# A change to a kernel

A Trainium2 kernel in Tile for eight cores. Each change is traced through the code before it is run; then its result is given, and at the end why.

## The inputs

From the reference program:

~~~python
kernel_name = 'mk_decoder_preln_d1_seqx_r8_b842ea'
~~~

The reference program's inputs, by name, type and shape, before any split over the cores:

~~~text
x: bfloat16 [8, 128, 512]
ctx_4096: bfloat16 [8, 128, 512]
mask_BxSxS2_ff0: bfloat16 [8, 128, 128]
L0_attn_w1: bfloat16 [512, 512]
L0_attn_w2: bfloat16 [512, 512]
L0_attn_b2: bfloat16 [512]
L0_attn_sparse_mask: bfloat16 [512, 512]
L0_xattn_wq: bfloat16 [512, 4096]
L0_xattn_wk: bfloat16 [512, 1024]
L0_xattn_wv: bfloat16 [512, 1024]
L0_xattn_wo: bfloat16 [4096, 512]
L0_ffn_w1q: bfloat16 [1376, 128]
L0_ffn_a1: bfloat16 [2, 512]
L0_ffn_b1: bfloat16 [1376, 2]
L0_ffn_w3q: bfloat16 [1376, 128]
L0_ffn_a3: bfloat16 [2, 512]
L0_ffn_b3: bfloat16 [1376, 2]
L0_ffn_w2q: bfloat16 [512, 344]
L0_ffn_a2: bfloat16 [2, 1376]
L0_ffn_b2: bfloat16 [512, 2]
~~~

## The kernel

This version passes the check below.

~~~python
import numpy as np
import ml_dtypes
from concourse import mybir
from concourse.libnrt import PhysicalAddress
from concourse.replica_groups import get_dma_mask_from_physical, logical_to_physical_core_id
BF = mybir.dt.bfloat16
F32 = mybir.dt.float32
ACT = mybir.ActivationFunctionType
OP = mybir.AluOpType
AX = mybir.AxisListType
ET = mybir.EngineType
EPS = 1e-5
def input_shard_spec():
    ax = ("core_a", "core_b", "hbm")
    return {
        "x": (ax, None, None),
        "ctx_4096": (ax, None, None),
        "mask_BxSxS2_ff0": (ax, None, None),
        "L0_attn_w1": (None, "hbm"),
        "L0_attn_w2": (("core_a", "core_b"), None),
        "L0_attn_sparse_mask": ("hbm", ("core_a", "core_b")),
    }
def _tables():
    d, seq = 128, 128
    inv = 1.0 / 10000.0 ** (np.arange(0, d, 2, dtype=np.float64) / d)
    ang = np.arange(seq, dtype=np.float64)[:, None] * inv[None, :]
    cos = np.concatenate([np.cos(ang), np.cos(ang)], -1).T
    sin = np.concatenate([np.sin(ang), np.sin(ang)], -1).T
    sgn = np.where(np.arange(d) < 64, 1.0, -1.0)[:, None]
    s = 1.0 / np.sqrt(128.0)
    tabs = [cos, sin, cos * s, -sgn * sin * s, sgn * cos * s, sin * s]
    return np.concatenate(tabs, 1).astype(np.float32).astype(ml_dtypes.bfloat16)
def kernel(tc, ins, outs):
    nc = tc.nc
    out = outs[0]
    ropec = nc.inline_tensor(_tables(), name="rope_consts")
    identc = nc.inline_tensor(np.eye(128, dtype=np.float32).astype(ml_dtypes.bfloat16), name="ident_const")
    sync = mybir.DependencyInfo(mybir.DependencyClass.Sync, mybir.DependencyReason.DATA)
    with (
        tc.sbuf_pool(name="w", bufs=1) as wp,
        tc.sbuf_pool(name="grp", bufs=3) as gp,
        tc.sbuf_pool(name="kk", bufs=2) as kp,
        tc.psum_pool(name="psq", bufs=2) as psq,
        tc.psum_pool(name="pss", bufs=2) as pss,
        tc.psum_pool(name="pst", bufs=2) as pst,
        tc.psum_pool(name="pso", bufs=1) as pso,
        tc.psum_pool(name="psacc", bufs=1) as psacc,
        tc.manual_schedule(engines={ET.PE, ET.Activation, ET.DVE, ET.Pool, ET.SP}),
    ):
        def mm(o, l, r, start, stop):
            nc.tensor.matmul(o, lhsT=l, rhs=r, start=start, stop=stop)
        def T(shape, name, dt=BF):
            return wp.tile(shape, dt, name=name)
        identt = T([128, 128], "identt")
        ident = identt[:]
        cst = T([128, 6, 128], "cst")
        w1 = T([128, 4, 256], "w1")
        w2 = T([128, 512], "w2")
        msk = T([128, 2, 128], "msk")
        x = T([128, 512], "x")
        ctx = T([128, 512], "ctx")
        b2a = T([1, 512], "b2a")
        am = T([128, 128], "am")
        wk = [T([128, 4, 512], f"wk{i}") for i in range(2)]
        wv = [T([128, 4, 512], f"wv{i}") for i in range(2)]
        wq = [T([128, 4, 512], f"wq{g}") for g in range(8)]
        wo = [T([128, 4, 512], f"wo{g}") for g in range(8)]
        w1n = T([86, 4, 512], "w1n")
        w3n = T([86, 4, 512], "w3n")
        w2n = T([128, 4, 344], "w2n")
        a13 = T([128, 512], "a13")
        a2n = T([64, 4, 384], "a2n")
        b1f = T([1, 2752], "b1f")
        b3f = T([1, 2752], "b3f")
        b2f = T([1, 1024], "b2f")
        wqr = ins["L0_xattn_wq"].rearrange("(c p) n -> p c n", p=128)
        wor = ins["L0_xattn_wo"].rearrange("(h p) n -> p h n", p=128)
        wkr = ins["L0_xattn_wk"].rearrange("(c p) n -> p c n", p=128)
        ld = nc.sync.dma_start
        ld(out=w2[:], in_=ins["L0_attn_w2"][:, :])
        ld(out=ident, in_=identc[:, :])
        ld(out=w1[:], in_=ins["L0_attn_w1"].rearrange("(c p) s -> p c s", p=128))
        ld(out=msk[:], in_=ins["L0_attn_sparse_mask"].rearrange("(c p) t -> p c t", p=128))
        ld(out=x[:], in_=ins["x"].rearrange("o s d -> (o s) d"))
        ld(out=ctx[:], in_=ins["ctx_4096"].rearrange("o s d -> (o s) d"))
        ld(out=b2a[:], in_=ins["L0_attn_b2"].rearrange("(o d) -> o d", o=1))
        ld(out=wk[0][:], in_=wkr[:, :, :512])
        zero = T([128, 512], "zero")
        nc.vector.memset(zero[:], 0.0)
        ones = T([1, 128], "ones")
        nc.vector.memset(ones[:], 1.0)
        epst = T([128, 1], "epst", F32)
        nc.vector.memset(epst[:], EPS)
        every = T([128, 8, 256], "every")
        mine = T([128, 256], "mine")
        full = T([128, 2, 8, 256], "full")
        nc.gpsimd.memset(full[:], 0.0)
        w1T = T([128, 4, 384], "w1T")
        w3T = T([128, 4, 384], "w3T")
        w2qT = T([128, 3, 512], "w2qT")
        bT = T([128, 4, 384], "bT")
        bT3 = T([128, 4, 384], "bT3")
        b2T = T([64, 512], "b2T")
        nc.gpsimd.memset(a13[:], 0.0)
        nc.gpsimd.memset(a2n[:], 0.0)
        nc.gpsimd.memset(w1T[:, :, 344:], 0.0)
        nc.gpsimd.memset(w3T[:, :, 344:], 0.0)
        nc.gpsimd.memset(w2qT[:, 2, :], 0.0)
        nc.gpsimd.memset(b2T[:], 0.0)
        nc.gpsimd.memset(bT[:], 0.0)
        def warm(n, cols=512):
            pw = pso.tile([128, 512], F32, name="po")
            for _ in range(n):
                mm(pw[:, :cols], zero[:, :128], zero[:, :cols], True, True)
        nc.scalar.preload_act_table_set('natural_log_exp_and_others')
        warm(5)
        def ln_scale(mv, tag):
            lv = T([128, 1], f"lv{tag}", F32)
            rs = T([128, 1], f"rs{tag}", F32)
            nc.scalar.activation(lv[:], mv[:, 1:2], ACT.Ln, bias=epst[:])
            nc.scalar.activation(rs[:], lv[:], ACT.Exp, scale=-0.5)
            return rs
        def ln_apply(dst, src, mv, rs):
            nc.vector.tensor_scalar(dst, src, mv[:, 0:1], rs[:], op0=OP.subtract, op1=OP.mult)
        def transpose4(src):
            p = pst.tile([128, 4, 128], BF, name="pt")
            for c in range(4):
                nc.tensor.transpose(p[:, c, :], src[:, c * 128:(c + 1) * 128], ident)
            return p
        def bc(i, n=4):
            return cst[:, i:i + 1, :].to_broadcast([128, n, 128])
        pt = transpose4(w2)
        w2T = T([128, 4, 128], "w2T")
        nc.vector.tensor_copy(w2T[:], pt[:])
        warm(2, 256)
        sta = T([128, 6], "sta", F32)
        mva = T([128, 2], "mva", F32)
        nc.vector.bn_stats(sta[:], x[:])
        pa = pss.tile([128, 512], F32, name="ps")
        for i in range(2):
            for c in range(4):
                mm(pa[:, i * 128:(i + 1) * 128], w1[:, c, i * 128:(i + 1) * 128], w2T[:, c, :], c == 0, c == 3)
        mine_i = nc.vector.tensor_mul(mine[:], pa[:, :256], msk[:].rearrange("p c t -> p (c t)"))
        def ldw(out, in_):
            i = nc.sync.dma_start(out=out, in_=in_)
            tc.add_manual_dep(i.ins, mine_i.ins.name, sync, reason="bulk loads queue behind the exchange")
        def ldq(g):
            ldw(wq[g][:], wqr[:, :, g * 512:(g + 1) * 512])
        def ldo(g):
            ldw(wo[g][:], wor[:, g * 4:(g + 1) * 4, :])
        with tc.collective(replica_groups=[list(range(8))], shared_outs=[every[:]], sems=1) as cc:
            (recv,) = cc.sems
            inc = cc.remote_dma_broadcast_einops(every[:], mine[:], remote_sem=recv, repeat="R p f -> S p R f")
            cc.wait_inc(recv, inc, acquire=[every[:]])
        wvr = ins["L0_xattn_wv"].rearrange("(c p) n -> p c n", p=128)
        ldw(cst[:], ropec[:, :].rearrange("p (a b) -> p a b", a=6))
        ldw(wk[1][:], wkr[:, :, 512:])
        ldq(0)
        ldw(wv[0][:], wvr[:, :, :512])
        ldq(1)
        ldw(am[:], ins["mask_BxSxS2_ff0"].rearrange("o s d -> (o s) d"))
        ldq(2)
        ldw(wv[1][:], wvr[:, :, 512:])
        ldw(w1n[:], ins["L0_ffn_w1q"].rearrange("(c q k) d -> q c (k d)", c=4, k=4))
        ldq(3)
        ldo(0)
        ldq(4)
        ldw(w3n[:], ins["L0_ffn_w3q"].rearrange("(c q k) d -> q c (k d)", c=4, k=4))
        ldo(1)
        ldq(5)
        for i, nm in enumerate(("L0_ffn_a1", "L0_ffn_a3")):
            ldw(a13[64 * i:64 * i + 64:32, :], ins[nm][:, :])
        ldw(a2n[0:64:32, :, :344], ins["L0_ffn_a2"].rearrange("r (c q) -> r c q", c=4))
        ldw(b1f[:], ins["L0_ffn_b1"].rearrange("(o h) r -> o (h r)", o=1))
        ldw(b3f[:], ins["L0_ffn_b3"].rearrange("(o h) r -> o (h r)", o=1))
        ldw(b2f[:], ins["L0_ffn_b2"].rearrange("(o h) r -> o (h r)", o=1))
        ldo(2)
        ldq(6)
        ldw(w2n[:], ins["L0_ffn_w2q"].rearrange("(c p) j -> p c j", p=128))
        ldo(3)
        ldq(7)
        for g in range(4, 8):
            ldo(g)
        kr = T([128, 8, 128], "kr")
        kr2 = T([128, 8, 128], "kr2")
        def kproj(t):
            pk = psq.tile([128, 4, 128], F32, name="pq")
            for j in range(4):
                for c in range(4):
                    mm(pk[:, j, :], wk[t][:, c, j * 128:(j + 1) * 128], ctxT[:, c, :], c == 0, c == 3)
            return pk
        def krope(t, ks, kw, which):
            dst, a, b = ((kr, 2, 3), (kr2, 5, 4))[which]
            m1 = kp.tile([128, 4, 128], BF, name="m1")
            m2 = kp.tile([128, 4, 128], BF, name="m2")
            return (
                lambda e: e.tensor_mul(m1[:], ks[:], bc(a)),
                lambda e: e.tensor_mul(m2[:], kw[:], bc(b)),
                lambda e: e.tensor_add(dst[:, 4 * t:4 * t + 4, :], m1[:], m2[:]),
            )
        nc.vector.bn_aggr(mva[:], sta[:])
        rsa = ln_scale(mva, "a")
        pc = transpose4(ctx)
        ctxT = T([128, 4, 128], "ctxT")
        nc.scalar.copy(ctxT[:], pc[:])
        nc.scalar.preload_act_table_set('gelu_and_others')
        xn = T([128, 512], "xn")
        ln_apply(xn[:], x[:], mva, rsa)
        px = transpose4(xn)
        xnT = T([128, 4, 128], "xnT")
        nc.vector.tensor_copy(xnT[:], px[:])
        pk0 = kproj(0)
        ks0 = kp.tile([128, 4, 128], BF, name="ks")
        kw0 = kp.tile([128, 4, 128], BF, name="kw")
        nc.scalar.copy(ks0[:], pk0[:])
        k0a = krope(0, ks0, kw0, 0)
        k0b = krope(0, ks0, kw0, 1)
        ev = every[:].rearrange("p (q h) (i t) -> p h i q t", h=2, i=2)
        ge = T([128, 512], "ge", F32)
        x1 = T([128, 512], "x1", F32)
        py = []
        for s in range(2):
            p = pss.tile([128, 2, 128], F32, name="ps")
            py.append(p)
            mm(p[:].rearrange("p q t -> p (q t)"), ones[:], b2a[:, s * 256:s * 256 + 256], True, False)
        for s in range(2):
            p = py[s]
            for h in range(2):
                for i in range(2):
                    mm(p[:], xnT[:, 2 * h + i, :], ev[:, h, i, 2 * s:2 * s + 2], False, h == 1 and i == 1)
            nc.scalar.activation(ge[:, s * 256:s * 256 + 256], p[:].rearrange("p q t -> p (q t)"), ACT.Gelu)
        nc.scalar.preload_act_table_set('natural_log_exp_and_others')
        k0b[0](nc.gpsimd)
        stb = T([128, 2, 6], "stb", F32)
        mvb = T([128, 2], "mvb", F32)
        k0a[0](nc.vector)
        for s in range(2):
            sl = slice(s * 256, s * 256 + 256)
            nc.vector.tensor_add(x1[:, sl], ge[:, sl], x[:, sl])
            nc.vector.bn_stats(stb[:, s, :], x1[:, sl])
        nc.vector.bn_aggr(mvb[:], stb[:].rearrange("p a b -> p (a b)"))
        rsb = ln_scale(mvb, "b")
        nc.scalar.copy(kw0[0:64], pk0[64:128])
        nc.scalar.copy(kw0[64:128], pk0[0:64])
        xn1 = T([128, 512], "xn1")
        warm(3)
        pk1 = kproj(1)
        xT = T([128, 4, 128], "xT")
        px1 = pst.tile([128, 4, 128], BF, name="pt")
        for s in range(2):
            sl = slice(s * 256, s * 256 + 256)
            ln_apply(xn1[:, sl], x1[:, sl], mvb, rsb)
        warm(2)
        for c in range(4):
            nc.tensor.transpose(px1[:, c, :], xn1[:, c * 128:(c + 1) * 128], ident)
        nc.vector.tensor_copy(xT[:], px1[:])
        k0a[1](nc.vector)
        k0a[2](nc.vector)
        for f in k0b[1:]:
            f(nc.gpsimd)
        ks1 = kp.tile([128, 4, 128], BF, name="ks")
        kw1 = kp.tile([128, 4, 128], BF, name="kw")
        nc.scalar.copy(ks1[:], pk1[:])
        nc.scalar.copy(kw1[0:64], pk1[64:128])
        nc.scalar.copy(kw1[64:128], pk1[0:64])
        k1 = [*krope(1, ks1, kw1, 0), *krope(1, ks1, kw1, 1)]
        S = {}
        v = T([128, 1024], "v")
        pacc = psacc.tile([128, 512], F32, name="pacc")
        def A(g):
            pq = psq.tile([128, 4, 128], F32, name="pq")
            for j in range(4):
                for c in range(4):
                    mm(pq[:, j, :], wq[g][:, c, j * 128:(j + 1) * 128], xT[:, c, :], c == 0, c == 3)
            q = gp.tile([128, 4, 128], BF, name="q")
            nc.scalar.copy(q[:], pq[:])
            S[g, "q"] = q
            S[g, "t"] = [gp.tile([128, 4, 128], BF, name=f"t{i + 1}") for i in range(2)]
        def R(g, i):
            nc.vector.tensor_mul(S[g, "t"][i][:], S[g, "q"][:], bc(i))
        def B(g):
            t1, t2 = S[g, "t"]
            ps = pss.tile([128, 4, 128], F32, name="ps")
            mm(ps[:], ident, am[:].rearrange("p (o k) -> p o k", o=1).to_broadcast([128, 4, 128]), True, False)
            for j in range(4):
                mm(ps[:, j, :], t1[:, j, :], kr[:, g, :], False, False)
                mm(ps[:, j, :], t2[:, j, :], kr2[:, g, :], False, j == 3)
            S[g, "s"] = ps
        def X(g):
            nm = gp.tile([128, 4], F32, name="nm")
            nc.vector.tensor_reduce(nm[:], S[g, "s"][:], axis=AX.X, op=OP.max, negate=True)
            S[g, "nm"] = nm
        def E(g):
            ps, nm = S[g, "s"], S[g, "nm"]
            p = gp.tile([128, 4, 128], BF, name="p")
            rs = gp.tile([128, 4], F32, name="rs")
            for j in range(4):
                nc.scalar.activation(p[:, j, :], ps[:, j, :], ACT.Exp, bias=nm[:, j:j + 1], accum_out=rs[:, j:j + 1])
            S[g, "p"] = p, rs
        def N(g, halves=1, eng=None):
            p, rs = S[g, "p"]
            rr = gp.tile([128, 4], F32, name="rr")
            pn = gp.tile([128, 4, 128], BF, name="pn")
            n = 4 // halves
            for h in range(halves):
                js = slice(h * n, h * n + n)
                nc.vector.reciprocal(rr[:, js], rs[:, js])
                (eng or nc.gpsimd).tensor_mul(
                    pn[:, js, :], p[:, js, :],
                    rr[:, js].rearrange("p (j o) -> p j o", o=1).to_broadcast([128, n, 128]))
            S[g, "pn"] = pn
        def C(g):
            pn = S[g, "pn"]
            pp = pst.tile([128, 4, 128], BF, name="pt")
            for j in range(4):
                nc.tensor.transpose(pp[:, j, :], pn[:, j, :], ident)
            S[g, "pp"] = pp
        def P(g):
            pT = gp.tile([128, 4, 128], BF, name="pT")
            nc.vector.tensor_copy(pT[:], S[g, "pp"][:])
            S[g, "pT"] = pT
        def D(g):
            po = pso.tile([128, 4, 128], F32, name="po")
            mm(po[:], v[:, g * 128:(g + 1) * 128], S[g, "pT"][:], True, True)
            oT = gp.tile([128, 4, 128], BF, name="oT")
            nc.scalar.copy(oT[:], po[:])
            S[g, "oT"] = oT
        def O(g):
            for j in range(4):
                mm(pacc[:], S[g, "oT"][:, j, :], wo[g][:, j, :], g == 0 and j == 0, g == 6 and j == 3)
        def vproj(t):
            pv = psq.tile([128, 512], F32, name="pq")
            for c in range(4):
                mm(pv[:], ctxT[:, c, :], wv[t][:, c, :], c == 0, c == 3)
            nc.vector.tensor_copy(v[:, t * 512:(t + 1) * 512], pv[:])
        def w13(src, dst, h):
            p = pst.tile([128, 2, 4, 86], BF, name="pt")
            for c in range(2):
                for k in range(4):
                    nc.tensor.transpose(p[:, c, k, :], src[:, 2 * h + c, k * 128:(k + 1) * 128], identt[:86, :86])
            nc.vector.tensor_copy(dst[:, 2 * h:2 * h + 2, :344].rearrange("p c (q k) -> p c k q", k=4), p[:])
        def w2t(js):
            p = pst.tile([128, len(js), 4, 128], BF, name="pt")
            n = 128 if js[0] < 2 else 88
            for i, j in enumerate(js):
                for c in range(4):
                    nc.tensor.transpose(p[:n, i, c, :], w2n[:, c, j * 128:j * 128 + n], ident)
            nc.vector.tensor_copy(w2qT[:n, js[0]:js[-1] + 1, :], p[:n].rearrange("p j c o -> p j (c o)"))
        aT = T([128, 4, 128], "aT")
        a2T = T([128, 12, 64], "a2T")
        def at():
            p = transpose4(a13)
            nc.vector.tensor_copy(aT[:], p[:])
        def a2t():
            p = pst.tile([128, 12, 64], BF, name="pt")
            for i in range(12):
                ci, j = divmod(i, 3)
                nc.tensor.transpose(p[:, i, :], a2n[:, ci, j * 128:(j + 1) * 128], identt[:64, :64])
            nc.vector.tensor_copy(a2T[:], p[:])
        def lora_b(k):
            src, dst, base = ((b1f, bT, 0), (b3f, bT3, 64))[k]
            for r in range(2):
                nc.gpsimd.tensor_copy(dst[base + 32 * r:base + 32 * r + 1, :, :344], src[:].rearrange("o (c q r) -> o r c q", r=2, c=4)[:, r])
        prep = {2: lambda: w13(w1n, w1T, 0), 3: lambda: w13(w1n, w1T, 1), 4: lambda: w13(w3n, w3T, 0),
                5: lambda: w13(w3n, w3T, 1), 6: lambda: w2t([0, 1]), 7: a2t}
        A(0)
        R(0, 0)
        R(0, 1)
        vproj(0)
        k1[0](nc.gpsimd)
        for g in range(8):
            if g >= 2:
                P(g - 2)
            if g >= 1:
                N(g - 1)
            if g + 1 < 8:
                A(g + 1)
            if g >= 2:
                D(g - 2)
            if g + 1 < 8:
                R(g + 1, 0)
            B(g)
            X(g)
            E(g)
            if g + 1 < 8:
                R(g + 1, 1)
            if g in prep:
                prep[g]()
            if g == 1:
                vproj(1)
            if g >= 3:
                O(g - 3)
            if g >= 1:
                C(g - 1)
            if g < 3:
                for f in k1[2 * g + 1:2 * g + 3]:
                    f(nc.gpsimd)
            if g == 3:
                nc.gpsimd.memset(bT3[:], 0.0)
            if g in (4, 5):
                lora_b(g - 4)
            if g == 6:
                for r in range(2):
                    nc.gpsimd.tensor_copy(b2T[32 * r:32 * r + 1, :], b2f[:].rearrange("o (q r) -> o r q", r=2)[:, r])
        P(6)
        at()
        O(5)
        D(6)
        w2t([2])
        p, rs = S[7, "p"]
        rr = gp.tile([128, 4], F32, name="rr")
        pn = gp.tile([128, 4, 128], BF, name="pn")
        pT = gp.tile([128, 4, 128], BF, name="pT")
        oT = gp.tile([128, 4, 128], BF, name="oT")
        hs = [slice(0, 2), slice(2, 4)]
        for js in hs:
            nc.vector.reciprocal(rr[:, js], rs[:, js])
            nc.vector.tensor_mul(pn[:, js, :], p[:, js, :], rr[:, js].rearrange("p (j o) -> p j o", o=1).to_broadcast([128, 2, 128]))
        pps = []
        for js in hs:
            pp = pst.tile([128, 2, 128], BF, name="pt")
            for j in range(2):
                nc.tensor.transpose(pp[:, j, :], pn[:, js.start + j, :], ident)
            pps.append(pp)
        for js, pp in zip(hs, pps):
            nc.vector.tensor_copy(pT[:, js, :], pp[:])
        O(6)
        for js, cp in zip(hs, (nc.scalar.copy, nc.vector.tensor_copy)):
            po = psq.tile([128, 2, 128], F32, name="pq")
            mm(po[:], v[:, 7 * 128:], pT[:, js, :], True, True)
            cp(oT[:, js, :], po[:])
        S[7, "oT"] = oT
        x2a = T([128, 512], "x2a", F32)
        nc.vector.tensor_add(x2a[:], pacc[:], x1[:])
        x2 = T([128, 512], "x2", F32)
        stc = T([128, 2, 6], "stc", F32)
        mvc = T([128, 2], "mvc", F32)
        for s in range(2):
            sl = slice(s * 256, s * 256 + 256)
            p7 = pss.tile([128, 256], F32, name="ps")
            for j in range(4):
                mm(p7[:], S[7, "oT"][:, j, :], wo[7][:, j, sl], j == 0, j == 3)
            nc.vector.tensor_add(x2[:, sl], p7[:], x2a[:, sl])
            nc.vector.bn_stats(stc[:, s, :], x2[:, sl])
        nc.vector.bn_aggr(mvc[:], stc[:].rearrange("p a b -> p (a b)"))
        rsc = ln_scale(mvc, "c")
        nc.scalar.preload_act_table_set('silu_and_others')
        warm(7)
        xc = xn
        nc.vector.tensor_scalar(xc[:], x2[:], mvc[:, 0:1], None, op0=OP.subtract)
        rsD = T([128, 128], "rsD")
        nc.vector.tensor_scalar(rsD[:], ident, rsc[:], None, op0=OP.mult)
        pf = psq.tile([128, 128], F32, name="pq")
        for c in range(4):
            mm(pf[:], xc[:, c * 128:(c + 1) * 128], rsD[:], c == 0, c == 3)
        yf = T([128, 128], "yf")
        nc.vector.tensor_copy(yf[:], pf[:])
        p = psq.tile([128, 4, 128], F32, name="pq")
        for c in range(4):
            mm(p[:, c, :], xc[:, c * 128:(c + 1) * 128], rsD[:], c == 0, c == 3)
        yT = T([128, 4, 128], "yT")
        nc.scalar.copy(yT[:], p[:])
        gT = T([128, 4, 3, 128], "gT")
        G = {}
        def base(c):
            pg = psq.tile([128, 3, 128], F32, name="pq")
            pup = pss.tile([128, 3, 128], F32, name="ps")
            G[c] = pg, pup
            for dst, wt in ((pg, w1T), (pup, w3T)):
                for j in range(3):
                    mm(dst[:, j, :], wt[:, c, j * 128:(j + 1) * 128], yf[:], j == 0, False)
        def lora(c):
            pg, pup = G[c]
            for dst, bt in ((pg, bT), (pup, bT3)):
                for j in range(3):
                    mm(dst[:, j, :], bt[:, c, j * 128:(j + 1) * 128], u[:], False, j == 2)
            sg = kp.tile([128, 3, 128], BF, name="sg")
            nc.scalar.activation(sg[:], pg[:], ACT.Silu)
            nc.vector.tensor_mul(gT[:, c], sg[:], pup[:])
        base(0)
        base(1)
        pu = pso.tile([128, 128], F32, name="po")
        for c in range(4):
            mm(pu[:], aT[:, c, :], yT[:, c, :], c == 0, c == 3)
        u = T([128, 128], "u")
        nc.vector.tensor_scalar(u[:], pu[:], 0.5, None, op0=OP.mult)
        lora(0)
        lora(1)
        g1 = T([128, 3, 128], "g1")
        gf = T([128, 3, 128], "gf")
        nc.vector.tensor_add(g1[:], gT[:, 0], gT[:, 1])
        pvv = pso.tile([64, 128], F32, name="po")
        def lora2(c):
            for j in range(3):
                mm(pvv[:], a2T[:, c * 3 + j, :], gT[:, c, j, :], c == 0 and j == 0, c == 3 and j == 2)
        base(2)
        lora(2)
        nc.vector.tensor_add(gf[:], g1[:], gT[:, 2])
        base(3)
        lora(3)
        lora2(0)
        lora2(1)
        lora2(2)
        pz = [psacc.tile([128, 512], F32, name="pacc"), pst.tile([128, 256], F32, name="pt")]
        for s in range(2):
            for j in range(3):
                mm(pz[s][:, :256], gf[:, j, :], w2qT[:, j, s * 256:s * 256 + 256], j == 0, False)
        lora2(3)
        vv = T([64, 128], "vv")
        nc.scalar.mul(vv[:], pvv[:], 0.5)
        z = T([128, 512], "z")
        for s in range(2):
            sl = slice(s * 256, s * 256 + 256)
            for j in range(3):
                mm(pz[s][:, :256], gT[:, 3, j, :], w2qT[:, j, sl], False, False)
            mm(pz[s][:, :256], vv[:], b2T[:, sl], False, True)
            nc.vector.tensor_add(z[:, sl], pz[s][:, :256], x2[:, sl])
        with tc.collective(replica_groups=[list(range(8))], shared_outs=[full[:]], sems=2) as cc:
            for arm in tc.SwitchCoreId([ET.Pool], n=128):
                rank = arm.logical % 8
                dst = logical_to_physical_core_id(arm.logical - rank)
                mask = get_dma_mask_from_physical(arm.pa.phys, dst)
                to = PhysicalAddress.from_phys(dst)
                if rank == 0:
                    cc.wait_entry_barrier(synchronizes=[full[:]])
                for s in range(2):
                    if rank:
                        cc.remote_dma(full[:, s, rank], z[:, s * 256:s * 256 + 256], remote_sem=cc.sems[s],
                                      pid=to.pnc, routing_id=to.rid, dma_engine_mask=mask)
                    else:
                        cc.wait_inc(cc.sems[s], sum(
                            bin(get_dma_mask_from_physical(logical_to_physical_core_id(arm.logical + r), dst)).count("1")
                            for r in range(1, 8)), acquire=[full[:, s]])
        for s in range(2):
            sl = slice(s * 256, s * 256 + 256)
            nc.sync.dma_start(out=out[1:, :, sl].rearrange("b s d -> s b d"), in_=full[:, s, 1:])
        nc.scalar.dma_start(out=out[0], in_=z[:])
~~~

## The check

Each version is built for the chip and then run in the instruction-level simulator with its race detector on. The run must end, and the outputs must be finite and agree with the reference within bounds. A version can fail by a data race, a semaphore race, a deadlock, NaN or inf, wrong values, a read of memory that it has not written, or a refusal by the build. The simulator fills memory that was never written with NaN and refuses most reads of bytes that still belong to an earlier tile. Tile gives a tile its slot at its first write; tiles of one tag take their slots in the order in which the code first writes them, while other ready work may be reordered; a deadlock over slots is found when the kernel is built.

## Change 1, to the kernel above

~~~diff
--- before.py
+++ after.py
@@ -10,6 +10,7 @@
 AX = mybir.AxisListType
 ET = mybir.EngineType
 EPS = 1e-5
+NEG = -3.0e38
 def input_shard_spec():
     ax = ("core_a", "core_b", "hbm")
     return {
@@ -19,6 +20,9 @@
         "L0_attn_w1": (None, "hbm"),
         "L0_attn_w2": (("core_a", "core_b"), None),
         "L0_attn_sparse_mask": ("hbm", ("core_a", "core_b")),
+        "L0_ffn_w1q": (ax, None),
+        "L0_ffn_w3q": (ax, None),
+        "L0_ffn_w2q": (ax, None),
     }
 def _tables():
     d, seq = 128, 128
@@ -65,9 +69,8 @@
         wv = [T([128, 4, 512], f"wv{i}") for i in range(2)]
         wq = [T([128, 4, 512], f"wq{g}") for g in range(8)]
         wo = [T([128, 4, 512], f"wo{g}") for g in range(8)]
-        w1n = T([86, 4, 512], "w1n")
-        w3n = T([86, 4, 512], "w3n")
-        w2n = T([128, 4, 344], "w2n")
+        f13 = T([86, 4, 128], "f13")
+        f2 = T([64, 344], "f2")
         a13 = T([128, 512], "a13")
         a2n = T([64, 4, 384], "a2n")
         b1f = T([1, 2752], "b1f")
@@ -94,18 +97,14 @@
         every = T([128, 8, 256], "every")
         mine = T([128, 256], "mine")
         full = T([128, 2, 8, 256], "full")
-        nc.gpsimd.memset(full[:], 0.0)
-        w1T = T([128, 4, 384], "w1T")
-        w3T = T([128, 4, 384], "w3T")
-        w2qT = T([128, 3, 512], "w2qT")
+        fmine = T([128, 536], "fmine")
+        fall = T([128, 8, 536], "fall")
         bT = T([128, 4, 384], "bT")
         bT3 = T([128, 4, 384], "bT3")
         b2T = T([64, 512], "b2T")
         nc.gpsimd.memset(a13[:], 0.0)
         nc.gpsimd.memset(a2n[:], 0.0)
-        nc.gpsimd.memset(w1T[:, :, 344:], 0.0)
-        nc.gpsimd.memset(w3T[:, :, 344:], 0.0)
-        nc.gpsimd.memset(w2qT[:, 2, :], 0.0)
+        nc.gpsimd.memset(fmine[:], 0.0)
         nc.gpsimd.memset(b2T[:], 0.0)
         nc.gpsimd.memset(bT[:], 0.0)
         def warm(n, cols=512):
@@ -154,29 +153,32 @@
             cc.wait_inc(recv, inc, acquire=[every[:]])
         wvr = ins["L0_xattn_wv"].rearrange("(c p) n -> p c n", p=128)
         ldw(cst[:], ropec[:, :].rearrange("p (a b) -> p a b", a=6))
+        for i, nm in enumerate(("L0_ffn_w1q", "L0_ffn_w3q")):
+            ldw(f13[:, 2 * i:2 * i + 2, :], ins[nm].rearrange("(a p) d -> p a d", a=2))
+        ldw(f2[:], ins["L0_ffn_w2q"][:, :])
         ldw(wk[1][:], wkr[:, :, 512:])
         ldq(0)
         ldw(wv[0][:], wvr[:, :, :512])
+        ldw(am[:], ins["mask_BxSxS2_ff0"].rearrange("o s d -> (o s) d"))
         ldq(1)
-        ldw(am[:], ins["mask_BxSxS2_ff0"].rearrange("o s d -> (o s) d"))
         ldq(2)
         ldw(wv[1][:], wvr[:, :, 512:])
-        ldw(w1n[:], ins["L0_ffn_w1q"].rearrange("(c q k) d -> q c (k d)", c=4, k=4))
         ldq(3)
         ldo(0)
         ldq(4)
-        ldw(w3n[:], ins["L0_ffn_w3q"].rearrange("(c q k) d -> q c (k d)", c=4, k=4))
         ldo(1)
         ldq(5)
         for i, nm in enumerate(("L0_ffn_a1", "L0_ffn_a3")):
             ldw(a13[64 * i:64 * i + 64:32, :], ins[nm][:, :])
-        ldw(a2n[0:64:32, :, :344], ins["L0_ffn_a2"].rearrange("r (c q) -> r c q", c=4))
+        a2r = ins["L0_ffn_a2"].rearrange("r (c s i) -> r c s i", c=4, s=2)
+        for s in range(2):
+            ldw(a2n[0:64:32, :, s * 128:s * 128 + 128], a2r[:, :, s, :128])
+            ldw(a2n[0:64:32, :, 256 + s * 44:300 + s * 44], a2r[:, :, s, 128:])
         ldw(b1f[:], ins["L0_ffn_b1"].rearrange("(o h) r -> o (h r)", o=1))
         ldw(b3f[:], ins["L0_ffn_b3"].rearrange("(o h) r -> o (h r)", o=1))
         ldw(b2f[:], ins["L0_ffn_b2"].rearrange("(o h) r -> o (h r)", o=1))
         ldo(2)
         ldq(6)
-        ldw(w2n[:], ins["L0_ffn_w2q"].rearrange("(c p) j -> p c j", p=128))
         ldo(3)
         ldq(7)
         for g in range(4, 8):
@@ -206,6 +208,11 @@
         nc.scalar.preload_act_table_set('gelu_and_others')
         xn = T([128, 512], "xn")
         ln_apply(xn[:], x[:], mva, rsa)
+        py = []
+        for s in range(2):
+            p = pss.tile([128, 2, 128], F32, name="ps")
+            py.append(p)
+            mm(p[:].rearrange("p q t -> p (q t)"), ones[:], b2a[:, s * 256:s * 256 + 256], True, False)
         px = transpose4(xn)
         xnT = T([128, 4, 128], "xnT")
         nc.vector.tensor_copy(xnT[:], px[:])
@@ -218,11 +225,6 @@
         ev = every[:].rearrange("p (q h) (i t) -> p h i q t", h=2, i=2)
         ge = T([128, 512], "ge", F32)
         x1 = T([128, 512], "x1", F32)
-        py = []
-        for s in range(2):
-            p = pss.tile([128, 2, 128], F32, name="ps")
-            py.append(p)
-            mm(p[:].rearrange("p q t -> p (q t)"), ones[:], b2a[:, s * 256:s * 256 + 256], True, False)
         for s in range(2):
             p = py[s]
             for h in range(2):
@@ -243,7 +245,17 @@
         nc.scalar.copy(kw0[0:64], pk0[64:128])
         nc.scalar.copy(kw0[64:128], pk0[0:64])
         xn1 = T([128, 512], "xn1")
-        warm(3)
+        warm(1)
+        pf13 = pst.tile([128, 4, 86], BF, name="pt")
+        for i in range(4):
+            nc.tensor.transpose(pf13[:, i, :], f13[:, i, :], identt[:86, :86])
+        pf2 = pst.tile([128, 3, 64], BF, name="pt")
+        f2v = f2[:].rearrange("p (s i) -> p s i", s=2)
+        nc.tensor.transpose(pf2[:, 0, :], f2v[:, 0, :128], identt[:64, :64])
+        nc.tensor.transpose(pf2[:, 1, :], f2v[:, 1, :128], identt[:64, :64])
+        f2t = T([64, 2, 44], "f2t")
+        nc.gpsimd.tensor_copy(f2t[:], f2v[:, :, 128:])
+        nc.tensor.transpose(pf2[:88, 2, :], f2t[:].rearrange("p s i -> p (s i)"), identt[:64, :64])
         pk1 = kproj(1)
         xT = T([128, 4, 128], "xT")
         px1 = pst.tile([128, 4, 128], BF, name="pt")
@@ -256,8 +268,15 @@
         nc.vector.tensor_copy(xT[:], px1[:])
         k0a[1](nc.vector)
         k0a[2](nc.vector)
+        nc.vector.tensor_copy(fmine[:, :344], pf13[:].rearrange("p a b -> p (a b)"))
+        nc.vector.tensor_copy(fmine[:, 344:472], pf2[:, 0:2, :].rearrange("p a b -> p (a b)"))
+        nc.vector.tensor_copy(fmine[:88, 472:], pf2[:88, 2, :])
         for f in k0b[1:]:
             f(nc.gpsimd)
+        with tc.collective(replica_groups=[list(range(8))], shared_outs=[fall[:]], sems=1) as cc:
+            (recv,) = cc.sems
+            inc = cc.remote_dma_broadcast_einops(fall[:], fmine[:], remote_sem=recv, repeat="R p f -> S p R f")
+            cc.wait_inc(recv, inc, acquire=[fall[:]])
         ks1 = kp.tile([128, 4, 128], BF, name="ks")
         kw1 = kp.tile([128, 4, 128], BF, name="kw")
         nc.scalar.copy(ks1[:], pk1[:])
@@ -281,15 +300,19 @@
         def B(g):
             t1, t2 = S[g, "t"]
             ps = pss.tile([128, 4, 128], F32, name="ps")
-            mm(ps[:], ident, am[:].rearrange("p (o k) -> p o k", o=1).to_broadcast([128, 4, 128]), True, False)
-            for j in range(4):
-                mm(ps[:, j, :], t1[:, j, :], kr[:, g, :], False, False)
+            for j in range(4):
+                mm(ps[:, j, :], t1[:, j, :], kr[:, g, :], j == 0, False)
                 mm(ps[:, j, :], t2[:, j, :], kr2[:, g, :], False, j == 3)
             S[g, "s"] = ps
         def X(g):
+            mx = gp.tile([128, 4], F32, name="mx")
             nm = gp.tile([128, 4], F32, name="nm")
-            nc.vector.tensor_reduce(nm[:], S[g, "s"][:], axis=AX.X, op=OP.max, negate=True)
+            sm = gp.tile([128, 4, 128], F32, name="sm")
+            for j in range(4):
+                nc.vector.tensor_tensor_reduce(sm[:, j, :], S[g, "s"][:, j, :], am[:], 1.0, NEG, OP.add, OP.max, mx[:, j:j + 1])
+            nc.vector.tensor_scalar(nm[:], mx[:], -1.0, None, op0=OP.mult)
             S[g, "nm"] = nm
+            S[g, "s"] = sm
         def E(g):
             ps, nm = S[g, "s"], S[g, "nm"]
             p = gp.tile([128, 4, 128], BF, name="p")
@@ -327,25 +350,12 @@
             S[g, "oT"] = oT
         def O(g):
             for j in range(4):
-                mm(pacc[:], S[g, "oT"][:, j, :], wo[g][:, j, :], g == 0 and j == 0, g == 6 and j == 3)
+                mm(pacc[:], S[g, "oT"][:, j, :], wo[g][:, j, :], False, g == 7 and j == 3)
         def vproj(t):
             pv = psq.tile([128, 512], F32, name="pq")
             for c in range(4):
                 mm(pv[:], ctxT[:, c, :], wv[t][:, c, :], c == 0, c == 3)
             nc.vector.tensor_copy(v[:, t * 512:(t + 1) * 512], pv[:])
-        def w13(src, dst, h):
-            p = pst.tile([128, 2, 4, 86], BF, name="pt")
-            for c in range(2):
-                for k in range(4):
-                    nc.tensor.transpose(p[:, c, k, :], src[:, 2 * h + c, k * 128:(k + 1) * 128], identt[:86, :86])
-            nc.vector.tensor_copy(dst[:, 2 * h:2 * h + 2, :344].rearrange("p c (q k) -> p c k q", k=4), p[:])
-        def w2t(js):
-            p = pst.tile([128, len(js), 4, 128], BF, name="pt")
-            n = 128 if js[0] < 2 else 88
-            for i, j in enumerate(js):
-                for c in range(4):
-                    nc.tensor.transpose(p[:n, i, c, :], w2n[:, c, j * 128:j * 128 + n], ident)
-            nc.vector.tensor_copy(w2qT[:n, js[0]:js[-1] + 1, :], p[:n].rearrange("p j c o -> p j (c o)"))
         aT = T([128, 4, 128], "aT")
         a2T = T([128, 12, 64], "a2T")
         def at():
@@ -359,10 +369,13 @@
             nc.vector.tensor_copy(a2T[:], p[:])
         def lora_b(k):
             src, dst, base = ((b1f, bT, 0), (b3f, bT3, 64))[k]
+            v5 = src[:].rearrange("o (c s i r) -> o r c s i", r=2, c=4, s=2)
             for r in range(2):
-                nc.gpsimd.tensor_copy(dst[base + 32 * r:base + 32 * r + 1, :, :344], src[:].rearrange("o (c q r) -> o r c q", r=2, c=4)[:, r])
-        prep = {2: lambda: w13(w1n, w1T, 0), 3: lambda: w13(w1n, w1T, 1), 4: lambda: w13(w3n, w3T, 0),
-                5: lambda: w13(w3n, w3T, 1), 6: lambda: w2t([0, 1]), 7: a2t}
+                row = dst[base + 32 * r:base + 32 * r + 1]
+                nc.gpsimd.tensor_copy(row[:, :, :256].rearrange("o c (s i) -> o c s i", s=2), v5[:, r, :, :, :128])
+                nc.gpsimd.tensor_copy(row[:, :, 256:344].rearrange("o c (s i) -> o c s i", s=2), v5[:, r, :, :, 128:])
+        x1h = T([128, 512], "x1h")
+        x1l = T([128, 512], "x1l")
         A(0)
         R(0, 0)
         R(0, 1)
@@ -384,10 +397,17 @@
             E(g)
             if g + 1 < 8:
                 R(g + 1, 1)
-            if g in prep:
-                prep[g]()
             if g == 1:
                 vproj(1)
+                nc.vector.tensor_copy(x1h[:], x1[:])
+                nc.vector.tensor_sub(x1l[:], x1[:], x1h[:])
+            if g == 2:
+                mm(pacc[:], ident, x1h[:], True, False)
+                mm(pacc[:], ident, x1l[:], False, False)
+            if g == 6:
+                at()
+            if g == 7:
+                a2t()
             if g >= 3:
                 O(g - 3)
             if g >= 1:
@@ -403,10 +423,7 @@
                 for r in range(2):
                     nc.gpsimd.tensor_copy(b2T[32 * r:32 * r + 1, :], b2f[:].rearrange("o (q r) -> o r q", r=2)[:, r])
         P(6)
-        at()
         O(5)
-        D(6)
-        w2t([2])
         p, rs = S[7, "p"]
         rr = gp.tile([128, 4], F32, name="rr")
         pn = gp.tile([128, 4, 128], BF, name="pn")
@@ -416,6 +433,7 @@
         for js in hs:
             nc.vector.reciprocal(rr[:, js], rs[:, js])
             nc.vector.tensor_mul(pn[:, js, :], p[:, js, :], rr[:, js].rearrange("p (j o) -> p j o", o=1).to_broadcast([128, 2, 128]))
+        D(6)
         pps = []
         for js in hs:
             pp = pst.tile([128, 2, 128], BF, name="pt")
@@ -430,24 +448,17 @@
             mm(po[:], v[:, 7 * 128:], pT[:, js, :], True, True)
             cp(oT[:, js, :], po[:])
         S[7, "oT"] = oT
-        x2a = T([128, 512], "x2a", F32)
-        nc.vector.tensor_add(x2a[:], pacc[:], x1[:])
+        O(7)
         x2 = T([128, 512], "x2", F32)
-        stc = T([128, 2, 6], "stc", F32)
+        stc = T([128, 6], "stc", F32)
         mvc = T([128, 2], "mvc", F32)
-        for s in range(2):
-            sl = slice(s * 256, s * 256 + 256)
-            p7 = pss.tile([128, 256], F32, name="ps")
-            for j in range(4):
-                mm(p7[:], S[7, "oT"][:, j, :], wo[7][:, j, sl], j == 0, j == 3)
-            nc.vector.tensor_add(x2[:, sl], p7[:], x2a[:, sl])
-            nc.vector.bn_stats(stc[:, s, :], x2[:, sl])
-        nc.vector.bn_aggr(mvc[:], stc[:].rearrange("p a b -> p (a b)"))
+        nc.vector.bn_stats(stc[:], pacc[:])
+        nc.vector.bn_aggr(mvc[:], stc[:])
         rsc = ln_scale(mvc, "c")
         nc.scalar.preload_act_table_set('silu_and_others')
         warm(7)
         xc = xn
-        nc.vector.tensor_scalar(xc[:], x2[:], mvc[:, 0:1], None, op0=OP.subtract)
+        nc.vector.tensor_scalar(xc[:], pacc[:], mvc[:, 0:1], None, op0=OP.subtract)
         rsD = T([128, 128], "rsD")
         nc.vector.tensor_scalar(rsD[:], ident, rsc[:], None, op0=OP.mult)
         pf = psq.tile([128, 128], F32, name="pq")
@@ -455,20 +466,22 @@
             mm(pf[:], xc[:, c * 128:(c + 1) * 128], rsD[:], c == 0, c == 3)
         yf = T([128, 128], "yf")
         nc.vector.tensor_copy(yf[:], pf[:])
-        p = psq.tile([128, 4, 128], F32, name="pq")
+        p = pso.tile([128, 4, 128], F32, name="po")
         for c in range(4):
             mm(p[:, c, :], xc[:, c * 128:(c + 1) * 128], rsD[:], c == 0, c == 3)
         yT = T([128, 4, 128], "yT")
         nc.scalar.copy(yT[:], p[:])
+        nc.scalar.copy(x2[:], pacc[:])
         gT = T([128, 4, 3, 128], "gT")
         G = {}
         def base(c):
             pg = psq.tile([128, 3, 128], F32, name="pq")
             pup = pss.tile([128, 3, 128], F32, name="ps")
             G[c] = pg, pup
-            for dst, wt in ((pg, w1T), (pup, w3T)):
-                for j in range(3):
-                    mm(dst[:, j, :], wt[:, c, j * 128:(j + 1) * 128], yf[:], j == 0, False)
+            for dst, o in ((pg, 0), (pup, 172)):
+                mm(dst[:, 0, :], fall[:, 2 * c, o:o + 128], yf[:], True, False)
+                mm(dst[:, 1, :], fall[:, 2 * c + 1, o:o + 128], yf[:], False, False)
+                mm(dst[:88, 2, :], fall[:, 2 * c:2 * c + 2, o + 128:o + 172], yf[:], False, False)
         def lora(c):
             pg, pup = G[c]
             for dst, bt in ((pg, bT), (pup, bT3)):
@@ -479,7 +492,7 @@
             nc.vector.tensor_mul(gT[:, c], sg[:], pup[:])
         base(0)
         base(1)
-        pu = pso.tile([128, 128], F32, name="po")
+        pu = pst.tile([128, 128], F32, name="pt")
         for c in range(4):
             mm(pu[:], aT[:, c, :], yT[:, c, :], c == 0, c == 3)
         u = T([128, 128], "u")
@@ -498,21 +511,19 @@
         nc.vector.tensor_add(gf[:], g1[:], gT[:, 2])
         base(3)
         lora(3)
-        lora2(0)
-        lora2(1)
-        lora2(2)
+        nc.vector.tensor_add(gf[:], gf[:], gT[:, 3])
+        for c in range(4):
+            lora2(c)
         pz = [psacc.tile([128, 512], F32, name="pacc"), pst.tile([128, 256], F32, name="pt")]
-        for s in range(2):
-            for j in range(3):
-                mm(pz[s][:, :256], gf[:, j, :], w2qT[:, j, s * 256:s * 256 + 256], j == 0, False)
-        lora2(3)
         vv = T([64, 128], "vv")
         nc.scalar.mul(vv[:], pvv[:], 0.5)
         z = T([128, 512], "z")
         for s in range(2):
             sl = slice(s * 256, s * 256 + 256)
+            o = pz[s][:, :256].rearrange("p (r d) -> p r d", r=4)
             for j in range(3):
-                mm(pz[s][:, :256], gT[:, 3, j, :], w2qT[:, j, sl], False, False)
+                n = 128 if j < 2 else 88
+                mm(o, gf[:n, j, :], fall[:n, 4 * s:4 * s + 4, 344 + 64 * j:408 + 64 * j], j == 0, False)
             mm(pz[s][:, :256], vv[:], b2T[:, sl], False, True)
             nc.vector.tensor_add(z[:, sl], pz[s][:, :256], x2[:, sl])
         with tc.collective(replica_groups=[list(range(8))], shared_outs=[full[:]], sems=2) as cc:
~~~

### Trace

1. The hunks, in order.
   - `NEG` is added, and three shard specs so `w1q`, `w3q`, `w2q` arrive as 172, 172 and 64 rows per core.
   - `w1n/w3n/w2n` and `w1T/w3T/w2qT` go. `f13`, `f2`, `fmine`, `fall` come. `memset(full)` goes, `memset(fmine)` comes.
   - Loads are reordered; `a2n` takes a split column order.
   - `py` (tag `ps`) is written earlier.
   - `warm(3)` becomes `warm(1)`. `pf13` and `pf2` (pool `pst`, tag `pt`) and `f2t` are added before `kproj(1)`.
   - After the `xT` copy and `k0a`, three DVE copies fill `fmine`, then a broadcast fills `fall`.
   - `B` loses the mask matmul; `X` adds the mask with `tensor_tensor_reduce` into `sm`.
   - `O` always accumulates; `pacc` is seeded from `x1h` and `x1l`.
   - `prep` goes; `at` and `a2t` move into trips 6 and 7.
   - The tail uses `O(7)`, reads `pacc` directly, moves `yT`'s PSUM tile to `po` and `pu` to `pt`, and uses `fall` as the FFN weights.

2. FFN layout. `f13[:, i, :]` with i = 2·matrix + half puts w1 in `fmine` columns 0..171 and w3 in 172..343. Chunk c has 344 rows, ranks 2c and 2c+1. `base` takes 128 of the first, 128 of the second, then 44+44. `a2n` writes s·128 and 256+s·44, and `lora_b` splits 2752 = 4·2·172·2 likewise. The orders agree. For w2, columns 344+64j end at 536, the width of `fmine`, and `r d` = 4·64 fits 256 columns. Indices close.

3. `dst[:88, 2, :]` is written, then `lora` writes all 128 partitions without start. The Trainium skill, on PSUM, states that partitions 88..95 get their bit set with old data kept, so `lora` may add onto stale values there. Does this reach the result? `gf[:n, j, :]` stops at 88, and rows 88 and up of `a2T` for j=2 come from the zeroed columns of `a2n`. Finite stale data is therefore multiplied by zero. Whether the simulator's written-bit model treats the accumulation as a stale read is not settled by the printed lines, so this stays a small risk.

4. `pacc`: trip 2 issues `mm(pacc[:], ident, x1h[:], True, False)` and the `x1l` matmul; `O(0)` first runs at trip 3. PE writes PSUM in issue order. `O(7)` ends the group at g == 7. The seed goes through PE, so the bits are right. The later `pacc` tile in `pz` waits for `bn_stats`, `xc` and the `x2` copy, all earlier in the code.

5. `X`: `tensor_tensor_reduce` has one PSUM input and one SBUF input, `am`, so the one-PSUM-input rule is kept. `sm` is fp32 in SBUF and `E` reads it. The exact argument order of that builder is not in the printed lines. Per partition, the named removals (20160 bytes plus 2048 for `x2a`) exceed the additions of about 19.8 KB, so space closes.

6. `pst` slots: `bufs=2`, tag `pt`. First writes in order: w2's `pt`, `pc`, `px`, `pf13`, `pf2`, `px1`.
   - w2's tile takes slot 0, `pc` slot 1, `px` slot 0 once the `w2T` copy is done.
   - `pf13` takes slot 1 after the `ctxT` copy on ScalarE.
   - `pf2` takes slot 0 after the `xnT` copy on DVE.
   - `px1` is next and needs slot 1 or slot 0 again.
   Who releases `pf13`? Its only reader is `nc.vector.tensor_copy(fmine[:, :344], pf13[:]...)`. The readers of `pf2` are the two copies after that line.

7. Where do those reads stand on DVE? The order written is `ln_apply(xn1 ...)` twice, `nc.vector.tensor_copy(xT[:], px1[:])`, `k0a[1]`, `k0a[2]`, and only then the three `fmine` copies. The `xT` copy waits for the four PE transposes into `px1`. The first of these waits for a `pt` slot, which is held until the `fmine` copies run. Both slots are held, so no choice of slot helps.

8. Can DVE run the `fmine` copies first? They are ready early: `pf13` and `pf2` depend on loads and transposes that precede `px1` on PE. A free scheduler could choose them. The kernel, however, opens `tc.manual_schedule(engines={ET.PE, ET.Activation, ET.DVE, ET.Pool, ET.SP})`, which names DVE and PE, so their order is taken to be the written one. VectorE's queue is strict FIFO by the Trainium skill's tensor engine page, so the hardware does not overtake either. The starting kernel fits this reading: each `prep` tile is copied out before the next `pt` tile needs its slot, and `px1` there follows `pc` and `px`, already read. The cycle is PE (`px1`) → DVE (`fmine` copy, behind the `xT` copy) → PE.

9. The other pools under written order. `ps`: `pa` is read by `mine_i` before `py`'s second tile needs its slot. `pq`: `pk0` and `pk1` take the two slots, and `A(0)` and `vproj(0)` each follow ScalarE reads already written. `po`: D(6), `warm(7)` and `pvv` each follow a finished reader, and the `yT` tile follows the tile of `warm(7)`, which nobody reads. Loop trip 6 has `P(4)`, `at`, `C(5)`; trip 7 has `P(5)`, `a2t`, `C(6)`; the two `pps` come after `P(6)`. No second cycle appears.

10. `full`: `nc.gpsimd.memset(full[:], 0.0)` is removed and nothing replaces it. On rank 0 the seven senders fill `full[:, s, 1:]`, and `wait_inc` acquires it. On ranks 1 to 7 the arm only sends, yet the last loop on every core issues `in_=full[:, s, 1:]`. Those bytes are never written locally, so NaN goes into those cores' `out[1:]`, or the read is refused. Whether those cores' outputs are examined is not printed. This is a second fault, at the end of the run.

11. Weighing. The `pt` cycle is met when the kernel is built, on every core, provided manual scheduling keeps the written DVE order. The unwritten `full` would be met only at the end of a run. The forecast is a deadlock over the `pst` slots between `px1` and `pf13`/`pf2`, with the never-written read of `full` as the alternative if DVE work may be reordered.

Verdict before the run: it deadlocks (chance of passing: 8 in 100).

### Result

The version was refused by the build.

~~~text
AssertionError: matmul: the stationary operand (lhsT) lowers to [[4288, 128], [536, 2], [1, 44]], which must be a [K, M] pattern with exactly one free dimension (got 3 dims including the partition dim); slice or rearrange lhsT so its free dims merge (the compiler back end: "RHS AP can only have one free dimension")
~~~

## Trying a fix

The message prints the stationary operand as [[4288, 128], [536, 2], [1, 44]]: 8·536 = 4288 elements per row, then two ranks 536 apart with 44 columns each. That is `fall[:, 2 * c:2 * c + 2, o + 128:o + 172]`, which change 1 added in `base`. Its free dims cannot merge, since 44 is not 536. In the order 44 + 44, two matmuls of 44 would need an output at partition 44, so here the tails are packed first, as `f2t` does for w2. Packing into 128 zero-padded columns also lets the matmul write all of `dst[:, 2, :]`, which removes the stale partitions of step 3. The slot cycle of steps 6 to 8 comes later in the build and is mended by moving the `fmine` copies ahead of `px1`. Step 10's unwritten `full` gets its memset back.

~~~diff
--- before.py
+++ after.py
@@ -100,4 +100,5 @@
         fmine = T([128, 536], "fmine")
         fall = T([128, 8, 536], "fall")
+        ftail = T([128, 4, 2, 128], "ftail")
         bT = T([128, 4, 384], "bT")
         bT3 = T([128, 4, 384], "bT3")
@@ -106,4 +107,6 @@
         nc.gpsimd.memset(a2n[:], 0.0)
         nc.gpsimd.memset(fmine[:], 0.0)
+        nc.gpsimd.memset(full[:], 0.0)
+        nc.gpsimd.memset(ftail[:], 0.0)
         nc.gpsimd.memset(b2T[:], 0.0)
         nc.gpsimd.memset(bT[:], 0.0)
@@ -257,4 +260,7 @@
         nc.gpsimd.tensor_copy(f2t[:], f2v[:, :, 128:])
         nc.tensor.transpose(pf2[:88, 2, :], f2t[:].rearrange("p s i -> p (s i)"), identt[:64, :64])
+        nc.vector.tensor_copy(fmine[:, :344], pf13[:].rearrange("p a b -> p (a b)"))
+        nc.vector.tensor_copy(fmine[:, 344:472], pf2[:, 0:2, :].rearrange("p a b -> p (a b)"))
+        nc.vector.tensor_copy(fmine[:88, 472:], pf2[:88, 2, :])
         pk1 = kproj(1)
         xT = T([128, 4, 128], "xT")
@@ -269,7 +275,4 @@
         k0a[1](nc.vector)
         k0a[2](nc.vector)
-        nc.vector.tensor_copy(fmine[:, :344], pf13[:].rearrange("p a b -> p (a b)"))
-        nc.vector.tensor_copy(fmine[:, 344:472], pf2[:, 0:2, :].rearrange("p a b -> p (a b)"))
-        nc.vector.tensor_copy(fmine[:88, 472:], pf2[:88, 2, :])
         for f in k0b[1:]:
             f(nc.gpsimd)
@@ -423,4 +426,8 @@
                 for r in range(2):
                     nc.gpsimd.tensor_copy(b2T[32 * r:32 * r + 1, :], b2f[:].rearrange("o (q r) -> o r q", r=2)[:, r])
+                for i in range(2):
+                    nc.gpsimd.tensor_copy(
+                        ftail[:, :, i, :88].rearrange("p c (s k) -> p c s k", s=2),
+                        fall[:, :, 172 * i + 128:172 * i + 172].rearrange("p (c s) k -> p c s k", s=2))
         P(6)
         O(5)
@@ -482,5 +489,5 @@
                 mm(dst[:, 0, :], fall[:, 2 * c, o:o + 128], yf[:], True, False)
                 mm(dst[:, 1, :], fall[:, 2 * c + 1, o:o + 128], yf[:], False, False)
-                mm(dst[:88, 2, :], fall[:, 2 * c:2 * c + 2, o + 128:o + 172], yf[:], False, False)
+                mm(dst[:, 2, :], ftail[:, c, o // 172, :], yf[:], False, False)
         def lora(c):
             pg, pup = G[c]
~~~

Each slice of `ftail` is 128 adjacent columns, one free dim, in the order 44 + 44 that `a2n`, `lora_b` and `f2t` use. It costs 2048 bytes per partition, within the 2.4 KB that step 5's totals leave. The `fmine` copies now free both `pt` slots before `px1`. Open risks are the second broadcast, the meaning of `tensor_tensor_reduce` in the simulator, and the accuracy of the seeded `pacc`; none was reached by the build's refusal. A pass is somewhat more likely than not. Chance of passing: 66 in 100.

The patched version passed the check.

The run confirms the packed `ftail` operand; it was not run on a chip. The patch cures the refusal and gives up reading the 44-column tails in place. The moved `fmine` copies and the `full` memset were not tested alone, so step 8's cycle, which the text before this run gives as fact, is not proven. "none was reached by the build's refusal" is false of building: the calls for the second broadcast, `X` and the `pacc` seed precede `base` and had been accepted; their scheduling and simulation were still open.

## Why change 1 failed

The deciding rule is the message's own: a stationary operand is a [K, M] pattern with exactly one free dimension. A moving operand may have more, as the `fall` slice in the w2 matmul does in the patched version.

Before the change `wt[:, c, j * 128:(j + 1) * 128]` met the rule, because `w1T` and `w3T` kept each chunk's columns adjacent. The other two `fall` slices in `base` each stay inside one rank.

On a chip. The build refuses this version, so no program exists and nothing reaches a chip.

The trace in hindsight. Step 2 passed over the fault: it described "then 44+44" and ended "Indices close", checking layout and counts but not the pattern of each operand. Step 3 quoted only the output side, `dst[:88, 2, :]`, of the very line that failed. It also called the stale rows finite without showing it. Step 1 says that `a2t` moves into trip 7, but `prep` already ran it there; only `at` changed trips.

The forecast of step 11 was false as to the outcome, since the assertion is raised on the matmul itself, before any scheduling. The `pt` cycle of steps 6 to 8 rests on an assumed written order under `tc.manual_schedule`. The patched version no longer has that order of lines, so its pass does not show whether the cycle was real. Step 10's unwritten `full` was not run either; the patched version clears it again.

To carry over. For any matmul without `perf_mode=DoubleRow`, and above all when its weights are read in place from a gathered buffer, write out the lhsT slice as step and count pairs and check that its free dims merge into one. Matching element counts do not show this.
